# A change to a kernel

A Trainium2 kernel in Tile for eight cores. Each change is traced through the code before it is run; then its result is given, and at the end why.

## The inputs

From the reference program:

~~~python
kernel_name = 'mk_flamingo_gated_d1_seqx_r8_6d6b5d'
~~~

The reference program's inputs, by name, type and shape, before any split over the cores:

~~~text
x: bfloat16 [4, 256, 256]
ctx_1024: bfloat16 [4, 256, 128]
g_xattn: bfloat16 [1]
g_ffn: bfloat16 [1]
L0_xattn_Wq: bfloat16 [128, 128]
L0_xattn_bq: bfloat16 [128]
L0_xattn_Wk: bfloat16 [128, 128]
L0_xattn_bk: bfloat16 [128]
L0_ffn_rw1: bfloat16 [256, 128]
L0_ffn_rw2: bfloat16 [128, 8]
L0_ffn_w1: bfloat16 [8, 256, 1024]
L0_ffn_b1: bfloat16 [8, 1024]
L0_ffn_w2: bfloat16 [8, 1024, 256]
L0_ffn_b2: bfloat16 [8, 256]
~~~

## The kernel

This version passes the check below.

~~~python
from concourse import bass, mybir
from concourse.libnrt import (
    TRN2_NUM_CORES_PER_NODE,
    PhysicalAddress,
    get_dma_mask_from_physical,
    logical_to_physical_core_id,
)
from concourse.masks import make_identity
BF = mybir.dt.bfloat16
F32 = mybir.dt.float32
U32 = mybir.dt.uint32
FR = mybir.dt.float32r
ACTF = mybir.ActivationFunctionType
ALU = mybir.AluOpType
AX = mybir.AxisListType
ENG = mybir.EngineType
def input_shard_spec():
    ab = ("core_a", "core_b")
    return {
        "x": (ab, None, None),
        "ctx_1024": (ab, None, None),
        "L0_ffn_w1": ("hbm", None, None),
        "L0_ffn_b1": ("hbm", None),
        "L0_ffn_w2": ("hbm", None, None),
        "L0_ffn_b2": ("hbm", None),
    }
def kernel(tc, ins, outs):
    nc = tc.nc
    x, ctx, out = ins["x"], ins["ctx_1024"], outs[0]
    wq, wk, bq = ins["L0_xattn_Wq"], ins["L0_xattn_Wk"], ins["L0_xattn_bq"]
    rw1, rw2 = ins["L0_ffn_rw1"], ins["L0_ffn_rw2"]
    w1, b1, w2, b2 = ins["L0_ffn_w1"], ins["L0_ffn_b1"], ins["L0_ffn_w2"], ins["L0_ffn_b2"]
    NE, NCH, LAG = 4, 8, 3
    with (
        tc.sbuf_pool(name="const", bufs=1) as cp,
        tc.sbuf_pool(name="work", bufs=2) as wp,
        tc.psum_pool(name="ps", bufs=1) as pp,
        tc.manual_schedule(engines={ENG.PE, ENG.DVE, ENG.Activation, ENG.SP, ENG.Pool}),
    ):
        def ps(shape, dt, tag, bufs):
            return pp.tile(shape, dt, name=tag, tag=tag, bufs=bufs)
        def misc(shape, dt=F32):
            return ps(shape, dt, "m", 2)
        def half(shape=(128, 256), dt=F32):
            return ps(list(shape), dt, "s1", 3)
        def bank(shape, dt=F32):
            return ps(shape, dt, "y", 2)
        def load(q, shape, name, src):
            t = cp.tile(shape, BF, name=name)
            q.dma_start(out=t[:], in_=src)
            return t
        ctx_sb = load(nc.sync, [128, 2, 128], "ctx_sb", ctx[0].rearrange("(t p) c -> p t c", p=128))
        wq_sb = load(nc.scalar, [128, 128], "wq_sb", wq[:, :])
        wk_sb = load(nc.gpsimd, [128, 128], "wk_sb", wk[:, :])
        b1_sb = load(nc.gpsimd, [32, 128], "b1_sb", b1[:, :].rearrange("e (c p) -> (e c) p", p=128))
        nc.scalar.preload_act_table_set("gelu_and_others")
        x_sb = load(nc.sync, [128, 2, 256], "x_sb", x[0].rearrange("(t p) d -> p t d", p=128))
        bq_sb = load(nc.sync, [128, 1], "bq_sb", bq[:].rearrange("(p o) -> p o", o=1))
        par = nc.vector.partition_id() % 2
        w1_all = cp.tile([128, NE, 2, 1024], BF, name="w1_all")
        w1_sb = [w1_all[:, e] for e in range(NE)]
        w2_sb = [cp.tile([128, 8, 256], BF, name=f"w2_sb{e}") for e in range(NE)]
        def ld1(e, lo=0, hi=1024):
            nc.sync.dma_start(out=w1_sb[e][:, :, lo:hi], in_=w1[e, :, lo:hi].rearrange("(h p) i -> p h i", p=128))
        def ld2(e, lo=0, hi=8):
            nc.sync.dma_start(out=w2_sb[e][:, lo:hi], in_=w2[e, lo * 128:hi * 128].rearrange("(c p) d -> p c d", p=128))
        ld2(0, 0, 4)
        ld2(0, 4, 8)
        for e in range(1, NE):
            ld2(e)
        ld1(0, 0, 512)
        rw1_sb = load(nc.sync, [128, 2, 128], "rw1_sb", rw1[:, :].rearrange("(h p) r -> p h r", p=128))
        ld1(0, 512, 1024)
        ld1(1)
        nc.sync.dma_start(out=w1_all[:, 2:4].rearrange("p e h i -> p (e h) i"), in_=w1[2:4].rearrange("e (h p) i -> p (e h) i", p=128))
        zero = cp.tile([128, 256], BF, name="zero")
        nc.vector.memset(zero[:], 0.0)
        identf = cp.tile([128, 128], F32, name="identf")
        make_identity(nc, identf[:])
        gx_sb = load(nc.gpsimd, [128, 1], "gx_sb", ins["g_xattn"][:].partition_broadcast(128))
        nhalf = cp.tile([128, 2], F32, name="nhalf")
        nc.gpsimd.memset(nhalf[:], -0.5)
        eps = cp.tile([128, 1], F32, name="eps")
        nc.gpsimd.memset(eps[:], 1e-5)
        ones = cp.tile([128, 128], BF, name="ones")
        nc.gpsimd.memset(ones[:], 1.0)
        iota8 = cp.tile([128, 8], F32, name="iota8")
        nc.gpsimd.iota(iota8[:], pattern=[[1, 8]], base=0, channel_multiplier=0, allow_small_or_imprecise_dtypes=True)
        gf_sb = load(nc.gpsimd, [128, 1], "gf_sb", ins["g_ffn"][:].partition_broadcast(128))
        b2_sb = cp.tile([128, 128], BF, name="b2_sb")
        nc.gpsimd.memset(b2_sb[:], 0.0)
        nc.gpsimd.dma_start(out=b2_sb[0:8, :], in_=b2[:, :].rearrange("e (h p) -> (e h) p", p=128))
        rw2_sb = load(nc.gpsimd, [128, 8], "rw2_sb", rw2[:, :])
        ident = cp.tile([128, 128], BF, name="ident")
        nc.vector.tensor_copy(ident[:], identf[:])
        identr = cp.tile([128, 128], FR, name="identr")
        nc.vector.tensor_copy(identr[:], identf[:])
        nident2 = cp.tile([128, 2, 128], FR, name="nident2")
        nc.vector.tensor_scalar(nident2[:], identf[:].unsqueeze(1).to_broadcast([128, 2, 128]), -1.0, None, op0=ALU.mult)
        m6 = cp.tile([128, 2, 128], BF, name="m6")
        mask = cp.tile([128, 2, 8], BF, name="mask")
        cT = cp.tile([128, 2, 128], BF, name="cT")
        ct_bank = ps([128, 512], F32, "ct", 1)
        dm = ct_bank[:, 256:512]
        def warm(n, w=256):
            for _ in range(n):
                nc.tensor.matmul(dm[:, 0:w], lhsT=zero[:, 0:128], rhs=zero[:, 0:w], start=True, stop=True)
        warm(5)
        tr = misc([128, 256], BF)
        for t in range(2):
            nc.tensor.transpose(tr[:, t * 128:(t + 1) * 128], ctx_sb[:, t, :], ident[:])
        warm(1, 128)
        a_ps = misc([128, 256])
        nc.tensor.matmul(a_ps[:, 0:128], lhsT=wq_sb[:], rhs=wk_sb[:], start=True, stop=True)
        ctxT = cp.tile([128, 256], FR, name="ctxT")
        nc.vector.tensor_copy(ctxT[:], tr[:])
        a_sb = cp.tile([128, 128], FR, name="a_sb")
        nc.scalar.copy(a_sb[:], a_ps[:, 0:128])
        warm(1)
        bt_ps = half([128, 32], BF)
        nc.tensor.transpose(bt_ps[:], b1_sb[:], ident[0:32, 0:32])
        qb_ps = half([128, 1])
        nc.tensor.matmul(qb_ps[:], lhsT=wk_sb[:], rhs=bq_sb[:], start=True, stop=True)
        qb = cp.tile([128, 1], F32, name="qb")
        gb1 = cp.tile([128, 32], BF, name="gb1")
        nc.scalar.activation(gb1[:], bt_ps[:], ACTF.Gelu)
        b1T = cp.tile([128, 32], F32, name="b1T")
        nc.scalar.copy(b1T[:], bt_ps[:])
        tg = cp.tile([128, 2], F32, name="tg")
        nc.scalar.preload_act_table_set("natural_log_exp_and_others")
        nc.scalar.activation(tg[:, 0:1], gx_sb[:], ACTF.Exp, scale=2.0)
        q_ps = misc([128, 256])
        nc.tensor.matmul(q_ps[:], lhsT=a_sb[:], rhs=ctxT[:], start=True, stop=True)
        warm(3)
        mv1 = cp.tile([128, 2, 2], F32, name="mv1")
        st1 = cp.tile([128, 2, 6], F32, name="st1")
        nc.vector.bn_stats(st1[:, 0, :], x_sb[:, 0, :])
        nc.vector.tensor_copy(qb[:], qb_ps[:])
        nc.vector.bn_stats(st1[:, 1, :], x_sb[:, 1, :])
        qT = [cp.tile([128, 128], FR, name=f"qT{i}") for i in range(2)]
        for i in range(2):
            nc.vector.tensor_scalar(qT[i][:], q_ps[:, i * 128:(i + 1) * 128], qb[:], None, op0=ALU.add)
        en = []
        for i in range(2):
            e_ps = half()
            nc.tensor.matmul(e_ps[:], lhsT=qT[i][:], rhs=ctxT[:], start=True, stop=True)
            en.append(e_ps)
        cT_ps = ct_bank[:, 0:8].rearrange("p (h e) -> p h e", h=2)
        def cprime(e, hs=(0, 1), lo=0, hi=NCH):
            for h in hs:
                for c in range(lo, hi):
                    nc.tensor.matmul(cT_ps[:, h, e:e + 1], lhsT=w2_sb[e][:, c, h * 128:(h + 1) * 128], rhs=gb1[:, e * NCH + c:e * NCH + c + 1], start=c == 0, stop=c == NCH - 1)
        warm(4)
        rs1 = cp.tile([128, 2], F32, name="rs1")
        nms = cp.tile([128, 1], F32, name="nms")
        for t in range(2):
            nc.vector.bn_aggr(mv1[:, t, :], st1[:, t, :])
        nc.vector.tensor_scalar(rs1[:], mv1[:, :, 1], 1e-5, None, op0=ALU.add)
        negm = cp.tile([128, 2], F32, name="negm")
        for i in range(2):
            nc.vector.tensor_reduce(negm[:, i:i + 1], en[i][:], axis=AX.X, op=ALU.max, negate=True)
        nc.gpsimd.tensor_tensor(rs1[:], rs1[:], nhalf[:], op=ALU.pow)
        nc.gpsimd.tensor_scalar(nms[:], mv1[:, 0, 0:1], rs1[:, 0:1], -1.0, op0=ALU.mult, op1=ALU.mult)
        for tile in (m6, cT):
            nc.gpsimd.memset(tile[:], 0.0)
        every = [cp.tile([128, 8, w], BF, name=f"every{i}") for i, w in enumerate((256, 128, 128))]
        flags_all = cp.tile([128, 8, 8], F32, name="flags_all")
        rw1r = cp.tile([128, 2, 128], FR, name="rw1r")
        xs = [cp.tile([128, 256], FR, name=f"xs{t}") for t in range(2)]
        iotal = cp.tile([128, 4], F32, name="iotal")
        att = [cp.tile([128, 256], FR, name=f"att{i}") for i in range(2)]
        z = [cp.tile([128, 1], F32, name=f"z{i}") for i in range(2)]
        dz = [cp.tile([128, 128], FR, name=f"dz{i}") for i in range(2)]
        attT = cp.tile([128, 2, 256], FR, name="attT")
        xnT = [cp.tile([128, 2, 128], FR, name=f"xnT{t}") for t in range(2)]
        for i in range(2):
            nc.scalar.activation(att[i][:], en[i][:], ACTF.Exp, bias=negm[:, i:i + 1], accum_out=z[i][:])
        nc.scalar.activation(xs[0][:], x_sb[:, 0, :], ACTF.Identity, bias=nms[:], scale=rs1[:, 0:1])
        nc.vector.tensor_scalar(tg[:, 0:1], tg[:, 0:1], 1.0, None, op0=ALU.add)
        nc.vector.tensor_scalar(xs[1][:], x_sb[:, 1, :], mv1[:, 1, 0:1], rs1[:, 1:2], op0=ALU.subtract, op1=ALU.mult)
        nc.vector.reciprocal(z[0][:], z[0][:])
        nc.vector.reciprocal(tg[:, 0:1], tg[:, 0:1])
        nc.vector.tensor_scalar(dz[0][:], identr[:], z[0][:], None, op0=ALU.mult)
        nc.vector.reciprocal(z[1][:], z[1][:])
        nc.vector.tensor_scalar(tg[:, 0:1], tg[:, 0:1], -2.0, 1.0, op0=ALU.mult, op1=ALU.add)
        nc.vector.tensor_scalar(dz[1][:], identr[:], z[1][:], None, op0=ALU.mult)
        x2_ps = [bank([128, 256]) for _ in range(2)]
        for t in range(2):
            nc.tensor.matmul(x2_ps[t][:], lhsT=ident[:], rhs=x_sb[:, t, :], start=True, stop=False)
        cprime(0, (0,))
        warm(2)
        at_ps, xt_ps = [], []
        def att_transpose(i):
            q = half([128, 2, 128])
            p = [q[:, 0], half([128, 128])[:] if i else q[:, 1]]
            for j in range(2):
                nc.tensor.matmul(p[j], lhsT=att[i][:, j * 128:(j + 1) * 128], rhs=dz[i][:], start=True, stop=True)
            at_ps.append([q, p])
        def x_transpose(t):
            p = misc([128, 2, 128], FR)
            for j in range(2):
                nc.tensor.transpose(p[:, j, :], xs[t][:, j * 128:(j + 1) * 128], identr[:])
            xt_ps[t] = p
        xt_ps = {}
        x_transpose(1)
        cprime(0, (1,))
        att_transpose(0)
        att_transpose(1)
        x_transpose(0)
        cprime(1)
        nc.vector.tensor_scalar(xnT[1][:], xt_ps[1][:], tg[:, 0:1], None, op0=ALU.mult)
        nc.scalar.copy(attT[:, :, 0:128], at_ps[0][0][:])
        nc.vector.tensor_copy(attT[:, 0, 128:256], at_ps[1][1][0])
        nc.scalar.copy(attT[:, 1, 128:256], at_ps[1][1][1])
        nc.scalar.activation(xnT[0][:], xt_ps[0][:], ACTF.Copy, scale=tg[:, 0:1])
        t_ps = {1: misc([128, 2, 128])}
        def x2_rows(t):
            for j in range(2):
                nc.tensor.matmul(x2_ps[t][:], lhsT=xnT[t][:, j, :], rhs=attT[:, j, :], start=False, stop=j == 1)
        def x2_cols(h):
            for j in range(2):
                nc.tensor.matmul(t_ps[1][:, h, :], lhsT=attT[:, j, h * 128:(h + 1) * 128], rhs=xnT[1][:, j, :], start=False, stop=False)
        x2_rows(1)
        for h in range(2):
            nc.tensor.matmul(t_ps[1][:, h, :], lhsT=x_sb[:, 1, h * 128:(h + 1) * 128], rhs=ident[:], start=h == 0, stop=False)
        x2_rows(0)
        for h in range(2):
            x2_cols(h)
        warm(1)
        b2T = ct_bank[:, 8:16].rearrange("p (e h) -> p h e", h=2)
        cprime(2, (0,))
        nc.vector.tensor_copy(iotal[:], iota8[:, bass.ds(par * 4, 4)])
        acc = [cp.tile([128, 256], F32, name=f"acc{t}") for t in range(2)]
        x2c = cp.tile([128, 256], FR, name="x2c")
        mean1 = cp.tile([128, 128], FR, name="mean1")
        rsr = [cp.tile([128, 1], FR, name=f"rsr{t}") for t in range(2)]
        xn2T = cp.tile([128, 2, 256], BF, name="xn2T")
        xn2Ts = [xn2T[:, :, t * 128:(t + 1) * 128] for t in range(2)]
        xn2Tr = cp.tile([128, 2, 256], FR, name="xn2Tr")
        mv, rsb = {}, {}
        def stats(t):
            st = wp.tile([128, 6], F32, name="st", tag="st")
            nc.vector.bn_stats(st[:], x2_ps[t][:])
            return st
        def variance(t, st):
            m = wp.tile([128, 2], F32, name="mv", tag="mv")
            nc.vector.bn_aggr(m[:], st[:])
            nc.scalar.activation(rsr[t][:], m[:, 1:2], ACTF.Ln, bias=eps[:])
            return m
        m = variance(1, stats(1))
        st = stats(0)
        nc.vector.tensor_copy(mean1[:], m[:, 0:1].to_broadcast([128, 128]))
        m = variance(0, st)
        nc.vector.tensor_scalar(x2c[:], x2_ps[0][:], m[:, 0:1], None, op0=ALU.subtract)
        def spread(t):
            p = half([128, 128])
            nc.tensor.matmul(p[:], lhsT=rsr[t][:].to_broadcast([128, 128]), rhs=identr[:], start=True, stop=True)
            rsb[t] = cp.tile([128, 128], F32, name=f"rsb{t}")
            nc.scalar.activation(rsb[t][:], p[:], ACTF.Exp, scale=-0.5)
        def scaled(dst, t):
            nc.vector.tensor_tensor(dst[:, :, t * 128:(t + 1) * 128], t_ps[t][:], rsb[t][:].unsqueeze(1).to_broadcast([128, 2, 128]), op=ALU.mult)
        spread(1)
        nc.tensor.matmul(t_ps[1][:], lhsT=mean1[:], rhs=nident2[:], start=False, stop=True)
        cprime(2, (1,), 0, 4)
        spread(0)
        cprime(2, (1,), 4)
        cprime(3, (0,), 0, 4)
        t_ps[0] = misc([128, 2, 128], FR)
        for h in range(2):
            nc.tensor.transpose(t_ps[0][:, h, :], x2c[:, h * 128:(h + 1) * 128], identr[:])
        cprime(3, (0,), 4)
        cprime(3, (1,), 0, 4)
        nc.scalar.preload_act_table_set("gelu_and_others")
        nc.gpsimd.tensor_copy(rw1r[:], rw1_sb[:])
        nc.gpsimd.memset(flags_all[:], 0.0)
        for ev in every:
            nc.gpsimd.memset(ev[:, 1:8, :], 0.0)
        for t in (1, 0):
            for dst in (xn2T, xn2Tr):
                scaled(dst, t)
        hT = {}
        def gelu(e, c, s):
            t = wp.tile([128, 256], BF, name="hT", tag="hT", bufs=32)
            nc.scalar.activation(t[:], s[:], ACTF.Gelu, bias=b1T[:, e * NCH + c:e * NCH + c + 1])
            hT[e, c] = t
        def up(e, c):
            s = dm if c % 4 == 3 else misc([128, 256]) if (e, c) == (0, 4) else half()
            for h in range(2):
                nc.tensor.matmul(s[:], lhsT=w1_sb[e][:, h, c * 128:(c + 1) * 128], rhs=xn2T[:, h, :], start=h == 0, stop=h == 1)
            gelu(e, c, s)
        def up_first():
            cprime(3, (1,), 4)
            ss = [*(half() for _ in range(3)), dm]
            for t in (1, 0):
                if not t:
                    nc.tensor.matmul(ct_bank[:, 8:16], lhsT=b2_sb[:], rhs=ident[:, 0:8], start=True, stop=True)
                for c in range(4):
                    for h in range(2):
                        nc.tensor.matmul(ss[c][:, t * 128:(t + 1) * 128], lhsT=w1_sb[0][:, h, c * 128:(c + 1) * 128], rhs=xn2Ts[t][:, h, :], start=h == 0, stop=h == 1)
            router1()
            for t in range(2):
                nc.vector.tensor_scalar(acc[t][:], x2_ps[t][:], 0.5, None, op0=ALU.mult)
            nc.vector.tensor_copy(cT[:, :, 4:8], cT_ps)
            nc.vector.tensor_tensor(cT[:, :, 0:4], cT[:, :, 4:8], b2T, op=ALU.add)
            for c in range(4):
                gelu(0, c, ss[c])
        def c_rows():
            c_ps = misc([128, 256], BF)
            for h in range(2):
                nc.tensor.transpose(c_ps[:, h * 128:(h + 1) * 128], cT[:, h, :], ident[:])
            nc.vector.tensor_copy(c_sb[:], c_ps[:])
        ys = {}
        c_sb = cp.tile([128, 256], BF, name="c_sb")
        def down(e, c, t, first):
            nc.tensor.matmul(ys[e, t], lhsT=hT[e, c][:, t * 128:(t + 1) * 128], rhs=w2_sb[e][:, c, :], start=first, stop=c == NCH - 1)
        R = {}
        def router1():
            r_ps = misc([128, 256])
            for h in range(2):
                nc.tensor.matmul(r_ps[:], lhsT=rw1r[:, h, :], rhs=xn2Tr[:, h, :], start=h == 0, stop=h == 1)
            R["r"] = r_ps
        def router1b():
            hr = cp.tile([128, 256], F32, name="hr")
            r_ps = R["r"]
            nc.scalar.activation(hr[:], r_ps[:], ACTF.Gelu)
            hi = cp.tile([128, 256], BF, name="hi")
            lo = cp.tile([128, 256], BF, name="lo")
            nc.vector.tensor_copy(hi[:], hr[:])
            nc.vector.tensor_tensor(lo[:], hr[:], hi[:], op=ALU.subtract)
            R["hr"] = hi, lo
        cw = cp.tile([128, 2, 4], F32, name="cw")
        def gate():
            nc.scalar.activation(tg[:, 1:2], gf_sb[:], ACTF.Tanh)
        def router2():
            hr = R["hr"]
            l_ps = misc([128, 2, 8])
            for t in range(2):
                for i, part in enumerate(hr):
                    nc.tensor.matmul(l_ps[:, t, :], lhsT=part[:, t * 128:(t + 1) * 128], rhs=rw2_sb[:], start=i == 0, stop=i == 1)
            m8 = cp.tile([128, 2, 8], F32, name="m8")
            ix = cp.tile([128, 2, 8], U32, name="ix")
            for t in range(2):
                nc.vector.max(m8[:, t, :], l_ps[:, t, :])
            zs = cp.tile([128, 2, 8], F32, name="zs")
            nc.vector.tensor_tensor(zs[:], m8[:], m8[:, :, 0:1].to_broadcast([128, 2, 8]), op=ALU.subtract)
            nc.scalar.activation(zs[:], zs[:], ACTF.Tanh, scale=0.5)
            for t in range(2):
                nc.vector.max_index(ix[:, t, :], m8[:, t, :], l_ps[:, t, :])
            R["zs"], R["ix"] = zs, ix
        def router3():
            zs, ix = R["zs"], R["ix"]
            ixf = cp.tile([128, 2, 2], F32, name="ixf")
            nc.vector.tensor_copy(ixf[:], ix[:, :, 0:2])
            mk = mask[:].rearrange("p t (k e) -> p t k e", k=2)
            den = cp.tile([128, 2, 8], F32, name="den")
            nc.vector.tensor_scalar(den[:], zs[:], -1.0, 1.0, op0=ALU.mult, op1=ALU.add)
            nc.vector.tensor_tensor(mk, iotal[:].unsqueeze(1).unsqueeze(1).to_broadcast([128, 2, 2, 4]), ixf[:].unsqueeze(3).to_broadcast([128, 2, 2, 4]), op=ALU.is_equal)
            nc.vector.reciprocal(den[:], den[:])
            ex = cp.tile([128, 2, 8], F32, name="ex")
            nc.vector.scalar_tensor_tensor(ex[:], zs[:], 1.0, den[:], op0=ALU.add, op1=ALU.mult)
            zz = cp.tile([128, 2, 1], F32, name="zz")
            nc.vector.tensor_reduce(zz[:], ex[:], axis=AX.X, op=ALU.add)
            mw = cp.tile([128, 2, 2, 4], F32, name="mw")
            nc.vector.tensor_tensor(mw[:], mk, ex[:, :, 0:2].unsqueeze(3).to_broadcast([128, 2, 2, 4]), op=ALU.mult)
            nc.vector.reciprocal(zz[:], zz[:])
            nc.vector.tensor_tensor(cw[:], mw[:, :, 0, :], mw[:, :, 1, :], op=ALU.add)
            nc.vector.scalar_tensor_tensor(cw[:], cw[:], tg[:, 1:2], zz[:].to_broadcast([128, 2, 4]), op0=ALU.mult, op1=ALU.mult)
            w01 = cp.tile([128, 2, 2], F32, name="w01")
            R["w"] = w01, ex, zz
        cnt = cp.tile([128, 8], F32, name="cnt")
        def counts():
            n_ps = misc([128, 8])
            for t in range(2):
                nc.tensor.matmul(n_ps[:], lhsT=ones[:], rhs=mask[:, t, :], start=t == 0, stop=t == 1)
            nc.vector.tensor_copy(cnt[:], n_ps[:])
            nc.vector.tensor_scalar(m6[:, :, 4:8], cw[:], -1.0, None, op0=ALU.mult)
            w01, ex, zz = R["w"]
            nc.vector.scalar_tensor_tensor(w01[:], ex[:, :, 0:2], tg[:, 1:2], zz[:].to_broadcast([128, 2, 2]), op0=ALU.mult, op1=ALU.mult)
        m6T = cp.tile([128, 256], BF, name="m6T")
        def fold1():
            fl = cp.tile([128, 8], F32, name="fl")
            nc.vector.tensor_reduce(fl[:], flags_all[:, bass.ds(par, 4, step=2), :].rearrange("p r f -> p f r"), axis=AX.X, op=ALU.add)
            nc.vector.tensor_scalar(fl[:], fl[:], 0.0, None, op0=ALU.is_gt)
            g = cp.tile([128, 2, 2, 4], F32, name="g")
            f4 = fl[:].rearrange("p (k e) -> p k e", k=2).unsqueeze(1).to_broadcast([128, 2, 2, 4])
            nc.vector.tensor_tensor(g[:], f4, R["w"][0][:].unsqueeze(3).to_broadcast([128, 2, 2, 4]), op=ALU.mult)
            nc.vector.tensor_tensor(m6[:, :, 0:4], g[:, :, 0, :], g[:, :, 1, :], op=ALU.add)
        def fold2():
            wt_ps = misc([128, 256], BF)
            for t in range(2):
                nc.tensor.transpose(wt_ps[:, t * 128:(t + 1) * 128], m6[:, t, :], ident[:])
            nc.vector.tensor_copy(m6T[:], wt_ps[:])
        def fold3():
            for t in range(2):
                co = misc([128, 256])
                nc.tensor.matmul(co[:], lhsT=m6T[:, t * 128:(t + 1) * 128], rhs=c_sb[:], start=True, stop=True)
                nc.vector.tensor_tensor(acc[t][:], co[:], acc[t][:], op=ALU.add)
        parts = [ev[:, 0, :] for ev in every]
        def gather(dst, y, e, t, sl):
            nc.vector.scalar_tensor_tensor(dst, y, cw[:, t, e:e + 1], acc[t][:, sl], op0=ALU.mult, op1=ALU.add)
        groups = [(0, 0), (0, 1), (1, 0), (2, 0), (3, 0), (1, 1), (2, 1), (3, 1)]
        order, done = [], 0
        for g in range(NE * NCH):
            order.append(("up", g))
            while done < 64 and g != 3:
                e, c = groups[done // NCH][0], done % NCH
                if e * NCH + c > g - LAG or done >= 1.15 * (g - LAG + 1):
                    break
                order.append(("down", done))
                done += 1
        order += [("down", d) for d in range(done, 64)]
        def steps(todo):
            for kind, g in todo:
                if kind == "up":
                    if g == 0:
                        up_first()
                    elif g > 3:
                        up(g // NCH, g % NCH)
                    if g in hooks:
                        hooks[g]()
                else:
                    (e, t), c = groups[g // NCH], g % NCH
                    if c == 0:
                        ys[e, t] = bank([128, 256])[:]
                    down(e, c, t, c == 0)
                    if c == NCH - 1:
                        gather(parts[0] if e == NE - 1 else acc[t][:], ys[e, t], e, t, slice(0, 256))
        o = out[:, :, :].rearrange("b (t p) d -> t p b d", p=128)
        res = [cp.tile([128, 4, 256], BF, name=f"res{t}") for t in range(2)]
        def finish(i):
            t, lo = ((0, 0), (1, 0), (1, 128))[i]
            w = (256, 128, 128)[i]
            nc.vector.tensor_tensor(res[t][:, :, lo:lo + w], every[i][:, 0::2, :], every[i][:, 1::2, :], op=ALU.add)
            if i != 1:
                nc.sync.dma_start(out=o[t], in_=res[t][:])
        def last():
            for h in range(2):
                sl = slice(h * 128, (h + 1) * 128)
                for e, t in groups[-3:]:
                    y = half([128, 128])
                    for c in range(NCH):
                        nc.tensor.matmul(y[:], lhsT=hT[e, c][:, t * 128:(t + 1) * 128], rhs=w2_sb[e][:, c, sl], start=c == 0, stop=c == NCH - 1)
                    gather(parts[1 + h] if e == NE - 1 else acc[t][:, sl], y[:], e, t, sl)
        hooks = {4: router1b, 7: gate, 9: router2, 10: router3, 12: c_rows, 13: counts}
        split = order.index(("up", 14))
        steps(order[:split])
        with tc.collective(
            replica_groups=[list(range(8))],
            shared_outs=[*(ev[:, 1:8, :] for ev in every), flags_all[:]],
            sems=4,
        ) as cc:
            inc = cc.remote_dma_broadcast_einops(flags_all[:], cnt[:], remote_sem=cc.sems[3], repeat="R p f -> S p R f")
            cc.wait_inc(cc.sems[3], inc, acquire=[flags_all[:]])
            hooks = {22: fold1, 25: fold2, 28: fold3}
            node_cores = 4 * TRN2_NUM_CORES_PER_NODE
            def send(chunks):
                for arm in tc.SwitchCoreId([ENG.Pool], n=node_cores):
                    node = arm.node_id_4
                    rank = arm.logical % 8
                    first = arm.logical - rank
                    root = logical_to_physical_core_id(first, node)
                    pa = PhysicalAddress.from_phys(root, node_id=node)
                    if rank:
                        mask = get_dma_mask_from_physical(arm.pa.phys, root)
                        for i in chunks:
                            cc.remote_dma(
                                every[i][:, rank, :],
                                parts[i],
                                remote_sem=cc.sems[i],
                                pid=pa.pnc,
                                routing_id=pa.rid,
                                dma_engine_mask=mask,
                            )
                    else:
                        if chunks[0] == 0:
                            cc.wait_entry_barrier(synchronizes=[ev[:, 1:8, :] for ev in every])
                        total = sum(
                            get_dma_mask_from_physical(logical_to_physical_core_id(first + r, node), root).bit_count()
                            for r in range(1, 8)
                        )
                        for i in chunks:
                            cc.wait_inc(cc.sems[i], total, acquire=[every[i][:, 1:8, :]])
            cut = order.index(("down", 40))
            steps(order[split:cut])
            send((0,))
            steps(order[cut:-3 * NCH])
            last()
            finish(0)
            send((1, 2))
            finish(1)
            finish(2)
~~~

## The check

Each version is built for the chip and then run in the instruction-level simulator with its race detector on. The run must end, and the outputs must be finite and agree with the reference within bounds. A version can fail by a data race, a semaphore race, a deadlock, NaN or inf, wrong values, a read of memory that it has not written, or a refusal by the build. The simulator fills memory that was never written with NaN and refuses most reads of bytes that still belong to an earlier tile. Tile gives a tile its slot at its first write; tiles of one tag take their slots in the order in which the code first writes them, while other ready work may be reordered; a deadlock over slots is found when the kernel is built.

## Change 1, to the kernel above

~~~diff
--- before.py
+++ after.py
@@ -367,6 +367,9 @@
             nc.vector.scalar_tensor_tensor(cw[:], cw[:], tg[:, 1:2], zz[:].to_broadcast([128, 2, 4]), op0=ALU.mult, op1=ALU.mult)
             w01 = cp.tile([128, 2, 2], F32, name="w01")
             R["w"] = w01, ex, zz
+        def router():
+            router2()
+            router3()
         cnt = cp.tile([128, 8], F32, name="cnt")
         def counts():
             n_ps = misc([128, 8])
@@ -441,7 +444,7 @@
                     for c in range(NCH):
                         nc.tensor.matmul(y[:], lhsT=hT[e, c][:, t * 128:(t + 1) * 128], rhs=w2_sb[e][:, c, sl], start=c == 0, stop=c == NCH - 1)
                     gather(parts[1 + h] if e == NE - 1 else acc[t][:, sl], y[:], e, t, sl)
-        hooks = {4: router1b, 7: gate, 9: router2, 10: router3, 12: c_rows, 13: counts}
+        hooks = {5: router1b, 7: gate, 10: router, 12: c_rows, 13: counts}
         split = order.index(("up", 14))
         steps(order[:split])
         with tc.collective(
~~~

### Trace

1. The diff, hunk by hunk.
 - Hunk 1 adds a Python function `router()` that calls `router2()` and then `router3()`. It brings in no tile of its own. The calls touch `l_ps` (tag "m"), `m8`, `ix`, `zs`, `ixf`, `mask`, `den`, `ex`, `zz`, `mw`, `cw` and `w01`.
 - Hunk 2 changes `hooks`. `router1b` moves from 4 to 5, `router2` from 9 to 10, and `router3` stays at 10 through `router`. `gate` (7), `c_rows` (12) and `counts` (13) stay. Tags "m" and "s1" are involved, along with the ACT, DVE and PE orders.

2. Are names and keys valid? `router` is defined before the dictionary and `hooks[g]()` passes no argument. `R["r"]` is set by `router1()` inside `up_first()` at g=0. `R["hr"]` is set at g=5 and read at g=10. `R["zs"], R["ix"]` are set one call before `router3` reads them. `R["w"]` is set at 10 and read by `counts` at 13. `split = order.index(("up", 14))` lies after all of these, so none is lost when `hooks` is reassigned.

3. Does the first gather now precede `cw`? By the order loop, g=4 permits downs 0 and 1 (c <= 1, done < 2.3), g=5 permits down 2, and g=6 permits down 3. One more follows per step, so down 6 comes at g=9. Down 7 needs 7 <= g-3, hence g=10. In `steps`, the "up" branch calls `hooks[10]` before the following "down" entries. `router3` therefore writes `cw` before `gather(..., ys[0, 0], 0, 0, ...)` reads it. At g=10 downs 7, 8 and 9 follow (9 < 9.2), all after the hook.

4. Tag "m", two slots. The late first writes up to hook 13 are `t_ps[1]` (B), `t_ps[0]` (A), `r_ps` (B), the `up(0,4)` tile (A), `l_ps`, `c_ps` and `n_ps`. This order is unchanged, since no misc tile is created between g=4 and g=10 in either version.
 - Could `l_ps` wait for ever on `r_ps`? The only reader of `r_ps` is `nc.scalar.activation(hr[:], r_ps[:], ACTF.Gelu)`. It now sits on ACT after gelu(0,4) and gelu(0,5), whose matmuls stand on PE well before `l_ps`.
 - `up(0,4)` takes A, freed by the two `scaled` reads of `t_ps[0]`, which come earlier on DVE. `n_ps` needs the `max` and `max_index` reads of `l_ps`, both in hook 10, ahead of hook 13. There is no cycle.

5. Tag "s1", three slots. `up_first` takes three halves and `dm`. `up(0,5)` needs the slot of `ss[0]`, released by gelu(0,0), which is ahead on ACT. `up(0,6)` needs `ss[1]`, `up(0,7)` uses `dm` after gelu(0,3), and `up(1,0)` needs `ss[2]`. The `hr` activation between gelu(0,5) and gelu(0,6) waits only for `router1` matmuls issued on PE before up 4. The question of a PE/ACT cycle closes there.

6. Tag "y". Down 0, after up 4, takes a bank of `x2_ps`. Its last readers are the two `acc` tensor_scalar operations in `up_first`, placed on DVE before anything in `router1b`. Delaying `router1b` holds back no `y` release.

7. DVE order. `hi` and `lo` now come after up 5. No gather stands before hook 10, so nothing on DVE between hooks 5 and 10 waits on a later PE instruction. In hook 10 the order is `max` twice, `zs` subtract, `max_index` twice, then `ixf`, `den` and the rest. `den` reads `zs` written by the ACT Tanh, which waits for the DVE subtract already issued. Is that read unordered because two engines are involved? Both access the same tile `zs`, and the dependency tracking generates the semaphore. ACT order in the hook is gelu(1,2), then Tanh, and gelu(1,2) depends only on PE work before the hook.

8. Values. `tg[:, 1:2]` is written by `gate` at 7, before hook 10. `iotal` is written long before. The `hi`/`lo` split and `rw2_sb` are untouched, as is every shape. Engines and operands are the same: DVE and ACT read PSUM, and GpSimd gains nothing. Each tile is still created once, so SBUF is unchanged. PSUM stays at 2+3+2+1 = 8 banks.

9. Collective part. `cnt` is written by `counts` at 13 from `mask`, ahead of the broadcast traced after the split. Semaphore use and the `send` order do not change.

10. Weighing. The riskiest access is the first `cw` read in the gather at down 7, and the hook call inside the "up" branch of g=10 closes it. The next is the first write of `l_ps` on tag "m", closed by gelu(0,4) and the `hr` activation at hook 5. The rest is a timing shift, and the forecast is a pass.

Verdict before the run: it passes the check (chance of passing: 96 in 100).

### Result

The version passed the check.

## Why change 1 passed

A near version read memory that it had not written, or went out of bounds:

~~~text
concourse.bass_interp.WorkerFailure: Worker process crashed during simulation: 1 (exit code 1), 2 (exit code 1), 3 (exit code 1), 4 (exit code 1), 5 (exit code 1), 6 (exit code 1), 7 (exit code 1), 8 (exit code 1)
Worker 1 raised RuntimeError: Attempt to read data for sbuf tensor cw_400 (id: 79) accessed memory that's uninitialized
(The other workers' errors are in this exception's `raised`, and on stderr.)
~~~

From that version to this one:

~~~diff
--- before.py
+++ after.py
@@ -368,4 +368,7 @@
             w01 = cp.tile([128, 2, 2], F32, name="w01")
             R["w"] = w01, ex, zz
+        def router():
+            router2()
+            router3()
         cnt = cp.tile([128, 8], F32, name="cnt")
         def counts():
@@ -442,5 +445,5 @@
                         nc.tensor.matmul(y[:], lhsT=hT[e, c][:, t * 128:(t + 1) * 128], rhs=w2_sb[e][:, c, sl], start=c == 0, stop=c == NCH - 1)
                     gather(parts[1 + h] if e == NE - 1 else acc[t][:, sl], y[:], e, t, sl)
-        hooks = {6: router1b, 8: gate, 10: router2, 11: router3, 12: c_rows, 13: counts}
+        hooks = {5: router1b, 7: gate, 10: router, 12: c_rows, 13: counts}
         split = order.index(("up", 14))
         steps(order[:split])
~~~

The easiest break is the first read of `cw`. In the order loop, down 7 needs `7 <= g - LAG`, so it is placed at g=10. Down 7 has c = 7 = `NCH - 1`, so `steps` then calls `gather(...)`, which reads `cw[:, t, e:e + 1]`.

The only writers of `cw` are in `router3`. The map `hooks = {5: router1b, 7: gate, 10: router, 12: c_rows, 13: counts}` runs `router` from the "up" branch of g=10. The down entries of that step come later in `order`, so `router3` is traced before the gather and Tile sees an ordinary write followed by a read.

The near version had `10: router2, 11: router3`. Its g=10 step issued the gather, after down 7, before `router3` had been traced, so the read found no earlier write to depend on. The message names exactly that tile: `cw_400` "accessed memory that's uninitialized".

Inside `router`, `router2` sets `R["zs"], R["ix"]` before `router3` reads them. `router1b` at 5 and `gate` at 7 set `R["hr"]` and `tg[:, 1:2]` earlier still.

The deciding rule comes from the code: a dependency follows the order in which the Python code issues the accesses, and the hook must precede down 7.

The trace in hindsight. The forecast was right. Step 3 decided it. Its recount holds: downs 0 and 1 at g=4, then one per step to down 6 at g=9, and downs 7, 8 and 9 at g=10, since 9 < 9.2 and 10 is not. Step 10 named the same read as the riskiest. Steps 4 and 5 closed the slot cycles on "m" and "s1", and the clean build agrees. One reason in step 4 is false: it says that no misc tile is created between g=4 and g=10 in either version, but the version before the change creates `l_ps` in `router2` at g=9. The order of first writes on "m" is still unchanged, because no other misc tile is created between the `up(0,4)` tile and `c_ps`, so the conclusion holds. The clean build settles the doubts about slot cycles, and the simulator pass settles the `zs` handover for the checker only; a chip run is not run.

To carry over. When a hook is moved in an interleaved up/down schedule, compute the step at which the first dependent `gather` is issued, and check that the writer of its coefficient is called earlier in that same step or before it.
